# Prologue loads, bias transpose, gather order and four-engine interleaving reworked in the pipelined recommendation-head kernel

A Trainium2 kernel in raw Bass, reviewed for correctness before it was run.

## The reference

~~~python
import numpy as np
import jax
import jax.numpy as jnp
def _softmax(x, axis=-1):
    return jax.nn.softmax(x, axis=axis)
def _gelu(x):
    return jax.nn.gelu(x, approximate=True)
def _silu(x):
    return jax.nn.silu(x)
def _sigmoid(x):
    return jax.nn.sigmoid(x)
def _layernorm(x, axis=-1, eps=1e-05):
    m = jnp.mean(x, axis=axis, keepdims=True)
    v = jnp.var(x, axis=axis, keepdims=True)
    return (x - m) / jnp.sqrt(v + eps)
def _scatter_add(tgt, idx, src, axis=0):
    return tgt.at[idx].add(src)
def _segment_sum(src, seg, n):
    return jax.ops.segment_sum(src, seg, n)
kernel_name = 'mk_rec_standalone_d1_rec_r8_ae1365'
def setup_inputs(seed: int=0):
    np.random.seed(seed)
    _w = jnp.asarray
    def _rec_inputs():
        import jax
        import jax.numpy as jnp
        _rk = jax.random.key(seed)
        r_interactions = jnp.stack([jax.random.randint(jax.random.fold_in(jax.random.fold_in(_rk, 1), 0), (2048,), 1, 9997, jnp.int32), jax.random.randint(jax.random.fold_in(jax.random.fold_in(_rk, 1), 1), (2048,), 7, 1250, jnp.int32)], axis=1)
        return r_interactions
    r_interactions = _rec_inputs()
    def _L0_rec_setup():
        import jax, jax.numpy as jnp
        import numpy as np
        NUM_USERS = 12500
        NUM_ITEMS = 1250
        USER_DIM = 32
        ITEM_DIM = 32
        H1 = 128
        H2 = 128
        BATCH = 512
        key = jax.random.key(seed)
        ks = jax.random.split(key, 10)
        interactions = jax.random.randint(ks[0], (BATCH, 2), 0, NUM_ITEMS, dtype=jnp.int64)
        users_emb_w = jax.random.normal(ks[1], (NUM_USERS, USER_DIM), dtype=jnp.float32)
        items_emb_w = jax.random.normal(ks[2], (NUM_ITEMS, ITEM_DIM), dtype=jnp.float32)
        d_in = USER_DIM + ITEM_DIM
        w1 = jax.random.normal(ks[3], (H1, d_in), dtype=jnp.float32) / np.sqrt(d_in)
        b1 = jnp.zeros((H1,), dtype=jnp.float32)
        w2 = jax.random.normal(ks[4], (H2, H1), dtype=jnp.float32) / np.sqrt(H1)
        b2 = jnp.zeros((H2,), dtype=jnp.float32)
        head_in = NUM_ITEMS + H2
        w_head = jax.random.normal(ks[5], (NUM_ITEMS, head_in), dtype=jnp.float32) / np.sqrt(head_in)
        b_head = jnp.zeros((NUM_ITEMS,), dtype=jnp.float32)
        return {'interactions': interactions, 'users_emb_w': users_emb_w, 'items_emb_w': items_emb_w, 'w1': w1, 'b1': b1, 'w2': w2, 'b2': b2, 'w_head': w_head, 'b_head': b_head}
    _L0_rec_all = _L0_rec_setup()
    _L0_rec_in = {k: v for k, v in _L0_rec_all.items() if k in ('users_emb_w', 'items_emb_w', 'w1', 'b1', 'w2', 'b2', 'w_head', 'b_head')}
    del _L0_rec_all
    return {'r_interactions': r_interactions, 'L0_rec_users_emb_w': _L0_rec_in['users_emb_w'], 'L0_rec_items_emb_w': _L0_rec_in['items_emb_w'], 'L0_rec_w1': _L0_rec_in['w1'], 'L0_rec_b1': _L0_rec_in['b1'], 'L0_rec_w2': _L0_rec_in['w2'], 'L0_rec_b2': _L0_rec_in['b2'], 'L0_rec_w_head': _L0_rec_in['w_head'], 'L0_rec_b_head': _L0_rec_in['b_head']}
def reference(r_interactions, L0_rec_users_emb_w, L0_rec_items_emb_w, L0_rec_w1, L0_rec_b1, L0_rec_w2, L0_rec_b2, L0_rec_w_head, L0_rec_b_head):
    import jax
    import jax.numpy as jnp
    def _L0_rec_ref(interactions, users_emb_w, items_emb_w, w1, b1, w2, b2, w_head, b_head):
        import jax, jax.numpy as jnp
        import numpy as np
        NUM_USERS = 12500
        NUM_ITEMS = 1250
        USER_DIM = 32
        ITEM_DIM = 32
        H1 = 128
        H2 = 128
        BATCH = 512
        users = interactions[:, 0]
        items = interactions[:, 1]
        all_embed = jnp.concatenate([users_emb_w[users], items_emb_w[items]], axis=1)
        h = jax.nn.relu(all_embed @ w1.T + b1)
        h = jax.nn.relu(h @ w2.T + b2)
        cross = jax.nn.one_hot(items, NUM_ITEMS, dtype=h.dtype)
        head_in = jnp.concatenate([cross, h], axis=1)
        return jax.nn.sigmoid(head_in @ w_head.T + b_head)
    y = _L0_rec_ref(r_interactions, L0_rec_users_emb_w, L0_rec_items_emb_w, L0_rec_w1, L0_rec_b1, L0_rec_w2, L0_rec_b2, L0_rec_w_head, L0_rec_b_head)
    return y
_drawn_inputs = setup_inputs
def setup_inputs(seed=0):
    import zlib
    import numpy as np
    out = dict(_drawn_inputs(seed))
    spreads = {'L0_rec_b1': (0.0, 0.8), 'L0_rec_b2': (0.0, 0.762), 'L0_rec_b_head': (0.0, 0.1)}
    factors = {}
    for name, (base, spread) in spreads.items():
        noise = np.random.default_rng([zlib.crc32(name.encode()), seed]).standard_normal(out[name].shape)
        drawn = base * np.exp(spread * noise) if base else spread * noise
        out[name] = jnp.asarray(drawn.astype(out[name].dtype))
    for name, factor in factors.items():
        out[name] = (out[name] * factor).astype(out[name].dtype)
    return out
~~~

## The kernel before

This version passed the check below.

~~~python
from contextlib import ExitStack
import concourse.bass as bass
from concourse import mybir
P = 128
BANK = 512
SLOTS = 2
IN_FLIGHT = 4
WARM = 6
HALVED = tuple(range(1, 14))
STORED_WHOLE = (9, 10, 11)
ALU = mybir.AluOpType
ACT = mybir.ActivationFunctionType
F32 = mybir.dt.float32
F32R = mybir.dt.float32r
I32 = mybir.dt.int32
def rec_head_kernel(nc, pairs, user_rows, item_rows, w1T, b1, w2T, b2, w_hiddenT, b_head, out):
    B = pairs.shape[0]
    UD = user_rows.shape[1]
    K1, H1 = w1T.shape
    H2, N = w_hiddenT.shape
    ID = K1 - UD
    ITEM_ROW = ID + N
    ROW = UD + ITEM_ROW
    TILES = B // P
    LAST = TILES - 1
    BP = 10
    BC = N // BP
    chunks = [(c, min(BANK, N - c)) for c in range(0, N, BANK)]
    halves = [(0, N // 2), (N // 2, N - N // 2)]
    BANKS = len(chunks)
    SPARE = BANKS * BANK - P
    parts = [halves if t in HALVED else chunks for t in range(TILES)]
    stores = [[(0, N)] if t in STORED_WHOLE else parts[t] for t in range(TILES)]
    def parts_until(t):
        return sum(len(p) for p in parts[:t + 1])
    def banks_until(t):
        return sum(BANKS for u in range(t + 1) if u not in HALVED)
    assert B % P == 0 and H1 == P and H2 == P and 2 * K1 == P and item_rows.shape[1] == ITEM_ROW
    assert BP * BC == N and TILES > IN_FLIGHT and SPARE >= N and LAST % 2 == 1
    assert all(parts_until(t) == 2 * t + 3 for t in range(LAST - 1))
    pairs_v = pairs.rearrange("(p t) c -> p (t c)", p=P)
    out_v = out.rearrange("(p t) n -> p (t n)", p=P)
    bias_v = b_head.rearrange("(p c) -> p c", p=BP)
    with ExitStack() as ctx:
        def sb(name, shape, dt):
            return ctx.enter_context(nc.sbuf_tensor(name, shape, dt))
        def psum(name, shape, dt):
            return ctx.enter_context(nc.psum_tensor(name, shape, dt))
        def sem(name):
            return ctx.enter_context(nc.semaphore(name))
        rows = sb("rows", [P, TILES * ROW], F32)
        idx = sb("idx", [P, TILES * 2], I32)
        ident = sb("ident", [P, P], F32)
        w1T_f = sb("w1T_f", [2 * K1, H1], F32)
        w1T_hi = sb("w1T_hi", [2 * K1, H1], F32R)
        w1T_lo = sb("w1T_lo", [2 * K1, H1], F32R)
        w2T_sb = sb("w2T_sb", [H1, H2], F32)
        b1_sb = sb("b1_sb", [H1, 1], F32)
        b2_sb = sb("b2_sb", [H2, 1], F32)
        w_hid_f = sb("w_hid_f", [H2, N], F32)
        w_hid_hi = sb("w_hid_hi", [H2, N], F32R)
        w_hid_lo = sb("w_hid_lo", [H2, N], F32R)
        bias_f = sb("bias_f", [BP, BC], F32)
        bias_hi = sb("bias_hi", [BP, BC], F32R)
        bias_lo = sb("bias_lo", [BP, BC], F32R)
        bias_parts = sb("bias_parts", [P, N], F32R)
        bias_sel = sb("bias_sel", [P, P], F32R)
        warm = sb("warm", [P, 1], F32)
        warm_pe = sb("warm_pe", [P, BANK], F32)
        emb = sb("emb", [P, 2 * K1], F32)
        embT = sb("embT", [2 * K1, P], F32R)
        h1T = sb("h1T", [H1, P], F32)
        h2T_f = sb("h2T_f", [H2, P], F32)
        h2T_hi = [sb(f"h2T_hi{s}", [H2, P], F32R) for s in range(SLOTS)]
        h2T_lo = [sb(f"h2T_lo{s}", [H2, P], F32R) for s in range(SLOTS)]
        acc = [psum(f"acc{s}", [P, BANKS * BANK], F32) for s in range(SLOTS)]
        ps_x = psum("ps_x", [P, BANK], F32)
        ps_h = psum("ps_h", [P, BANK], F32)
        s_idx = sem("s_idx")
        s_w1 = sem("s_w1")
        s_w2 = sem("s_w2")
        s_b12 = sem("s_b12")
        s_hidden = sem("s_hidden")
        s_bhead = sem("s_bhead")
        s_rows = [sem(f"s_rows{t}") for t in range(TILES)]
        s_zero = sem("s_zero")
        s_ident = sem("s_ident")
        s_const = sem("s_const")
        s_warm_pe = sem("s_warm_pe")
        s_hid_hi = sem("s_hid_hi")
        s_hid_f = sem("s_hid_f")
        s_hid_lo = sem("s_hid_lo")
        s_bias_split = sem("s_bias_split")
        s_bias_row = sem("s_bias_row")
        s_w1_parts = sem("s_w1_parts")
        s_emb_hi = sem("s_emb_hi")
        s_emb = sem("s_emb")
        s_xT = sem("s_xT")
        s_embT = sem("s_embT")
        s_l1 = sem("s_l1")
        s_h1 = sem("s_h1")
        s_l2 = sem("s_l2")
        s_h2_hi = sem("s_h2_hi")
        s_h2 = sem("s_h2")
        s_h2_lo = sem("s_h2_lo")
        s_acc = sem("s_acc")
        s_sum = sem("s_sum")
        s_prob = sem("s_prob")
        s_out = sem("s_out")
        s_bank_acc = sem("s_bank_acc")
        def second_layer(t):
            return acc[1][:, SPARE:SPARE + P] if t == 0 else ps_h[:, P:2 * P]
        def embedding(t):
            return rows[:, t * ROW:t * ROW + K1]
        def logits(t, c=0, n=N):
            return rows[:, t * ROW + K1 + c:t * ROW + K1 + c + n]
        block = ctx.enter_context(nc.Block())
        @block.sync
        def _(sp):
            sp.dma_start(idx[:], pairs_v).then_inc(s_idx, 16)
            sp.dma_start(bias_f[:], bias_v).then_inc(s_bhead, 16)
            for half in range(2):
                sp.dma_start(w1T_f[half * K1:(half + 1) * K1, :], w1T).then_inc(s_w1, 16)
            sp.dma_start(w2T_sb[:], w2T).then_inc(s_w2, 16)
            sp.wait_ge(s_const, 3)
            sp.wait_ge(s_bias_split, 2)
            for r, part in enumerate((bias_hi, bias_lo)):
                sp.dma_start(bias_parts[r:r + 1, :].bitcast(F32).rearrange("a (p c) -> a p c", p=BP),
                             part[:].bitcast(F32)).then_inc(s_bias_row, 16)
            for t in range(TILES):
                for i, (c, n) in enumerate(stores[t][:-1] if t == LAST else stores[t]):
                    sp.wait_ge(s_prob, parts_until(t) if t in STORED_WHOLE else parts_until(t - 1) + i + 1)
                    sp.dma_start(out_v[:, t * N + c:t * N + c + n], logits(t, c, n)).then_inc(s_out, 16)
            sp.wait_ge(s_out, 16 * sum(len(s) for s in stores))
        @block.gpsimd
        def _(pool):
            nc.gpsimd.memset(ident[:], 0.0).then_inc(s_zero, 1)
            pool.wait_ge(s_zero, 1)
            nc.gpsimd.affine_select(out=ident[:], in_=ident[:], compare_op=ALU.not_equal, fill=1.0, base=0,
                                    pattern=[[-1, P]], channel_multiplier=1).then_inc(s_ident, 1)
            pool.wait_ge(s_idx, 16)
            for t in range(TILES):
                if t >= IN_FLIGHT:
                    pool.wait_ge(s_rows[t - IN_FLIGHT], 32)
                at = t * ROW
                nc.gpsimd.indirect_dma_start(
                    out=rows[:, at + UD:at + ROW], out_offset=None, in_=item_rows,
                    in_offset=bass.IndirectOffsetOnAxis(ap=idx[:, 2 * t + 1:2 * t + 2], axis=0),
                ).then_inc(s_rows[t], 16)
                nc.gpsimd.indirect_dma_start(
                    out=rows[:, at:at + UD], out_offset=None, in_=user_rows,
                    in_offset=bass.IndirectOffsetOnAxis(ap=idx[:, 2 * t:2 * t + 1], axis=0),
                ).then_inc(s_rows[t], 16)
        @block.vector
        def _(dve):
            nc.vector.memset(warm_pe[:], 0.0).then_inc(s_warm_pe, 1)
            nc.vector.memset(warm[:], 0.0).then_inc(s_const, 1)
            nc.vector.memset(bias_sel[:].bitcast(F32), 0.0).then_inc(s_const, 1)
            nc.vector.memset(bias_parts[:].bitcast(F32), 0.0).then_inc(s_const, 1)
            dve.wait_ge(s_const, 3)
            nc.vector.memset(bias_sel[0:2, :].bitcast(F32), 1.0).then_inc(s_const, 1)
            dve.wait_ge(s_bhead, 16)
            nc.vector.tensor_copy(bias_hi[:], bias_f[:]).then_inc(s_bias_split, 1)
            dve.wait_ge(s_bias_split, 1)
            nc.vector.tensor_tensor(bias_lo[:], bias_f[:], bias_hi[:].bitcast(F32),
                                    ALU.subtract).then_inc(s_bias_split, 1)
            dve.wait_ge(s_w1, 32)
            nc.vector.tensor_copy(w1T_hi[:], w1T_f[:]).then_inc(s_w1_parts, 1)
            dve.wait_ge(s_w1_parts, 1)
            nc.vector.tensor_tensor(w1T_lo[:], w1T_f[:], w1T_hi[:].bitcast(F32), ALU.subtract).then_inc(s_w1_parts, 1)
            def split_hidden(i):
                c, n = chunks[i]
                dve.wait_ge(s_hid_hi, i + 1)
                dve.wait_ge(s_hid_f, i + 1)
                nc.vector.tensor_tensor(w_hid_lo[:, c:c + n], acc[1][:, c:c + n], w_hid_hi[:, c:c + n].bitcast(F32),
                                        ALU.subtract).then_inc(s_hid_lo, 1)
            def split_emb(t):
                dve.wait_ge(s_rows[t], 32)
                if t >= 1:
                    dve.wait_ge(s_xT, t)
                nc.vector.tensor_copy(emb[:, 0:K1].bitcast(F32R), embedding(t)).then_inc(s_emb_hi, 1)
                dve.wait_ge(s_emb_hi, t + 1)
                nc.vector.tensor_tensor(emb[:, K1:2 * K1], embedding(t), emb[:, 0:K1], ALU.subtract).then_inc(s_emb, 1)
            def copy_embT(t):
                dve.wait_ge(s_xT, t + 1)
                nc.vector.tensor_copy(embT[:], ps_x[:, 0:P]).then_inc(s_embT, 1)
            def split_h2(t):
                dve.wait_ge(s_h2, t + 1)
                nc.vector.tensor_tensor(h2T_lo[t % SLOTS][:], h2T_f[:], h2T_hi[t % SLOTS][:].bitcast(F32),
                                        ALU.subtract).then_inc(s_h2_lo, 1)
            def add_rows(t):
                for i in range(len(parts[t])):
                    add_part(t, i)
            def add_part(t, i):
                c, n = parts[t][i]
                if t in HALVED:
                    dve.wait_ge(s_acc, t)
                else:
                    dve.wait_ge(s_bank_acc, banks_until(t - 1) + i + 1)
                nc.vector.tensor_tensor(logits(t, c, n), acc[t % SLOTS][:, c:c + n], logits(t, c, n),
                                        ALU.add).then_inc(s_sum, 1)
            split_hidden(0)
            split_hidden(1)
            split_emb(0)
            split_hidden(2)
            copy_embT(0)
            split_emb(1)
            copy_embT(1)
            split_h2(0)
            split_emb(2)
            add_part(0, 0)
            copy_embT(2)
            split_h2(1)
            add_part(0, 1)
            add_part(0, 2)
            split_emb(3)
            copy_embT(3)
            for t in range(2, LAST - 1):
                add_part(t - 1, 0)
                if t + 2 < TILES:
                    split_emb(t + 2)
                split_h2(t)
                add_part(t - 1, 1)
                if t + 2 < TILES:
                    copy_embT(t + 2)
            split_h2(LAST - 1)
            add_rows(LAST - 2)
            add_part(LAST - 1, 0)
            split_h2(LAST)
            add_part(LAST - 1, 1)
            add_part(LAST - 1, 2)
            add_rows(LAST)
        @block.scalar
        def _(act):
            act.dma_start(b1_sb[:], b1.rearrange("(p a) -> p a", a=1)).then_inc(s_b12, 16)
            act.dma_start(b2_sb[:], b2.rearrange("(p a) -> p a", a=1)).then_inc(s_b12, 16)
            act.dma_start(w_hid_f[:], w_hiddenT).then_inc(s_hidden, 16)
            act.wait_ge(s_const, 1)
            nc.scalar.activation(warm[:], warm[:], ACT.Sigmoid)
            act.wait_ge(s_hidden, 16)
            for c, n in chunks:
                nc.scalar.activation(w_hid_hi[:, c:c + n], w_hid_f[:, c:c + n], ACT.Copy).then_inc(s_hid_hi, 1)
                nc.scalar.activation(acc[1][:, c:c + n], w_hid_f[:, c:c + n], ACT.Copy).then_inc(s_hid_f, 1)
            def relu_1(t):
                act.wait_ge(s_l1, t + 1)
                nc.scalar.activation(h1T[:], ps_h[:, 0:P], ACT.Relu, bias=b1_sb[:]).then_inc(s_h1, 1)
            def relu_2(t):
                act.wait_ge(s_l2, t + 1)
                nc.scalar.activation(h2T_hi[t % SLOTS][:], second_layer(t), ACT.Relu,
                                     bias=b2_sb[:]).then_inc(s_h2_hi, 1)
                if t >= 1:
                    act.wait_ge(s_h2_lo, t)
                nc.scalar.activation(h2T_f[:], second_layer(t), ACT.Relu, bias=b2_sb[:]).then_inc(s_h2, 1)
            def sigmoid(t, i):
                c, n = parts[t][i]
                act.wait_ge(s_sum, parts_until(t - 1) + i + 1)
                nc.scalar.activation(logits(t, c, n), logits(t, c, n), ACT.Sigmoid).then_inc(s_prob, 1)
            act.wait_ge(s_b12, 32)
            relu_1(0)
            relu_2(0)
            relu_1(1)
            relu_2(1)
            sigmoid(0, 0)
            relu_1(2)
            sigmoid(0, 1)
            relu_2(2)
            sigmoid(0, 2)
            for t in range(2, LAST):
                relu_1(t + 1)
                sigmoid(t - 1, 0)
                relu_2(t + 1)
                sigmoid(t - 1, 1)
            for t in range(LAST - 1, TILES):
                for i in range(len(parts[t])):
                    sigmoid(t, i)
            c, n = parts[LAST][-1]
            act.wait_ge(s_prob, parts_until(LAST))
            act.dma_start(out_v[:, LAST * N + c:LAST * N + c + n], logits(LAST, c, n)).then_inc(s_out, 16)
        @block.tensor
        def _(pe):
            def transpose(t):
                pe.wait_ge(s_emb, t + 1)
                nc.tensor.transpose(ps_x[:, 0:P], emb[:], ident[:]).then_inc(s_xT, 1)
            def layer_1(t):
                pe.wait_ge(s_embT, t + 1)
                nc.tensor.matmul(ps_h[:, 0:P], w1T_hi[:], embT[:], start=True, stop=False)
                nc.tensor.matmul(ps_h[:, 0:P], w1T_lo[:], embT[:], start=False, stop=True).then_inc(s_l1, 1)
            def next_layer_1(t):
                pe.wait_ge(s_h2, t)
                layer_1(t)
            def layer_2(t, sums=second_layer(1)):
                pe.wait_ge(s_h1, t + 1)
                nc.tensor.matmul(sums, w2T_sb[:], h1T[:], start=True, stop=True).then_inc(s_l2, 1)
            def one_pass(s, h, w, first, end, banks=chunks):
                for c, n in banks:
                    last = nc.tensor.matmul(acc[s][:, c:c + n], h, w[:, c:c + n], start=first, stop=end)
                return last
            def bias_pass(t, banks=chunks):
                if t == 1:
                    pe.wait_ge(s_hid_lo, BANKS)
                one_pass(t, bias_sel[:], bias_parts, True, False, banks)
            def hi_pass(t, s):
                pe.wait_ge(s_h2_hi, t + 1)
                one_pass(s, h2T_hi[s][:], w_hid_hi, False, False)
            def hi_lo_pass(s):
                one_pass(s, h2T_hi[s][:], w_hid_lo, False, False)
            def lo_pass(t, s):
                pe.wait_ge(s_h2_lo, t + 1)
                one_pass(s, h2T_lo[s][:], w_hid_hi, False, True).then_inc(s_acc, 1)
            def bank_head(t, i):
                s = t % SLOTS
                c, n = chunks[i]
                if t >= SLOTS:
                    pe.wait_ge(s_sum, parts_until(t - SLOTS))
                    nc.tensor.matmul(acc[s][:, c:c + n], bias_sel[:], bias_parts[:, c:c + n], start=True, stop=False)
                pe.wait_ge(s_h2_hi, t + 1)
                nc.tensor.matmul(acc[s][:, c:c + n], h2T_hi[s][:], w_hid_hi[:, c:c + n], start=False, stop=False)
                nc.tensor.matmul(acc[s][:, c:c + n], h2T_hi[s][:], w_hid_lo[:, c:c + n], start=False, stop=False)
                pe.wait_ge(s_h2_lo, t + 1)
                nc.tensor.matmul(acc[s][:, c:c + n], h2T_lo[s][:], w_hid_hi[:, c:c + n],
                                 start=False, stop=True).then_inc(s_bank_acc, 1)
            pe.wait_ge(s_warm_pe, 1)
            for _ in range(WARM):
                nc.tensor.matmul(ps_x[:], warm_pe[:, 0:P], warm_pe[:], start=True, stop=True)
            pe.wait_ge(s_ident, 1)
            transpose(0)
            pe.wait_ge(s_w1_parts, 2)
            pe.wait_ge(s_const, 4)
            pe.wait_ge(s_bias_row, 32)
            bias_pass(0)
            layer_1(0)
            bias_pass(1, chunks[:-1])
            pe.wait_ge(s_w2, 16)
            layer_2(0, second_layer(0))
            transpose(1)
            pe.wait_ge(s_h1, 1)
            layer_1(1)
            bank_head(0, 0)
            layer_2(1)
            bank_head(0, 1)
            transpose(2)
            bias_pass(1, chunks[-1:])
            bank_head(0, 2)
            def small_beside_head(t, s):
                next_layer_1(t + 1)
                hi_pass(t, s)
                hi_lo_pass(s)
                layer_2(t + 1)
                transpose(t + 2)
                lo_pass(t, s)
            small_beside_head(1, 1)
            with pe.Fori(1, LAST // 2) as i:
                for s in range(SLOTS):
                    t = 2 * i + s
                    pe.wait_ge(s_sum, 4 * i + (2 * s - 1))
                    one_pass(s, bias_sel[:], bias_parts, True, False)
                    small_beside_head(t, s)
            next_layer_1(LAST)
            bank_head(LAST - 1, 0)
            layer_2(LAST)
            bank_head(LAST - 1, 1)
            bank_head(LAST - 1, 2)
            bank_head(LAST, 0)
            bank_head(LAST, 1)
            bank_head(LAST, 2)
def kernel(r_interactions, L0_rec_users_emb_w, L0_rec_items_emb_w, L0_rec_w1, L0_rec_b1, L0_rec_w2, L0_rec_b2,
           L0_rec_w_head, L0_rec_b_head):
    import numpy as np
    import concourse.bacc as bacc
    from concourse.bass_utils import run_bass_kernel_spmd
    n_items = L0_rec_w_head.shape[0]
    head = np.asarray(L0_rec_w_head)
    arrays = {
        "pairs": np.asarray(r_interactions),
        "user_rows": np.asarray(L0_rec_users_emb_w),
        "item_rows": np.concatenate([np.asarray(L0_rec_items_emb_w), head[:, :n_items].T], axis=1),
        "w1T": np.asarray(L0_rec_w1).T,
        "b1": np.asarray(L0_rec_b1),
        "w2T": np.asarray(L0_rec_w2).T,
        "b2": np.asarray(L0_rec_b2),
        "w_hiddenT": head[:, n_items:].T,
        "b_head": np.asarray(L0_rec_b_head),
    }
    arrays = {name: np.ascontiguousarray(a) for name, a in arrays.items()}
    nc = bacc.Bacc("TRN2", target_bir_lowering=False, num_devices=1)
    args = [nc.dram_tensor(name, a.shape, mybir.dt.from_np(a.dtype), kind="ExternalInput").ap()
            for name, a in arrays.items()]
    args.append(nc.dram_tensor("probs", (r_interactions.shape[0], n_items), F32, kind="ExternalOutput").ap())
    rec_head_kernel(nc, *args)
    r = run_bass_kernel_spmd(nc, [arrays], core_ids=[0])
    return r.results[0]["probs"]
~~~

## The change

The change shortens the start of the kernel and tightens its steady loop. The setup loads are spread over three queues. `b1` and `b2` arrive as two contiguous rows that TensorE transposes into per-partition columns. The warm-up matmuls move to `acc[0]`, and tile 0's second layer moves into a free part of `ps_x`. From tile 3 on, each item gather is issued one tile early, and the PE, DVE and ACT streams are reordered so that the small layers hide between the head passes.

~~~diff
--- before.py
+++ after.py
@@ -4,11 +4,13 @@
 P = 128
 BANK = 512
 SLOTS = 2
 IN_FLIGHT = 4
-WARM = 6
+WARM = 3
+WARM_SHORT = (4, 3)
 HALVED = tuple(range(1, 14))
 STORED_WHOLE = (9, 10, 11)
+ITEM_FIRST = 3
 ALU = mybir.AluOpType
 ACT = mybir.ActivationFunctionType
 F32 = mybir.dt.float32
 F32R = mybir.dt.float32r
@@ -27,17 +29,16 @@
     BC = N // BP
     chunks = [(c, min(BANK, N - c)) for c in range(0, N, BANK)]
     halves = [(0, N // 2), (N // 2, N - N // 2)]
     BANKS = len(chunks)
-    SPARE = BANKS * BANK - P
     parts = [halves if t in HALVED else chunks for t in range(TILES)]
     stores = [[(0, N)] if t in STORED_WHOLE else parts[t] for t in range(TILES)]
     def parts_until(t):
         return sum(len(p) for p in parts[:t + 1])
     def banks_until(t):
         return sum(BANKS for u in range(t + 1) if u not in HALVED)
     assert B % P == 0 and H1 == P and H2 == P and 2 * K1 == P and item_rows.shape[1] == ITEM_ROW
-    assert BP * BC == N and TILES > IN_FLIGHT and SPARE >= N and LAST % 2 == 1
+    assert BP * BC == N and TILES > IN_FLIGHT and LAST % 2 == 1
     assert all(parts_until(t) == 2 * t + 3 for t in range(LAST - 1))
     pairs_v = pairs.rearrange("(p t) c -> p (t c)", p=P)
     out_v = out.rearrange("(p t) n -> p (t n)", p=P)
     bias_v = b_head.rearrange("(p c) -> p c", p=BP)
@@ -54,10 +55,10 @@
         w1T_f = sb("w1T_f", [2 * K1, H1], F32)
         w1T_hi = sb("w1T_hi", [2 * K1, H1], F32R)
         w1T_lo = sb("w1T_lo", [2 * K1, H1], F32R)
         w2T_sb = sb("w2T_sb", [H1, H2], F32)
-        b1_sb = sb("b1_sb", [H1, 1], F32)
-        b2_sb = sb("b2_sb", [H2, 1], F32)
+        b12_rows = sb("b12_rows", [2, P], F32)
+        b12_sb = sb("b12_sb", [P, 2], F32)
         w_hid_f = sb("w_hid_f", [H2, N], F32)
         w_hid_hi = sb("w_hid_hi", [H2, N], F32R)
         w_hid_lo = sb("w_hid_lo", [H2, N], F32R)
         bias_f = sb("bias_f", [BP, BC], F32)
@@ -79,8 +80,10 @@
         s_idx = sem("s_idx")
         s_w1 = sem("s_w1")
         s_w2 = sem("s_w2")
         s_b12 = sem("s_b12")
+        s_b12_T = sem("s_b12_T")
+        s_b12_sb = sem("s_b12_sb")
         s_hidden = sem("s_hidden")
         s_bhead = sem("s_bhead")
         s_rows = [sem(f"s_rows{t}") for t in range(TILES)]
         s_zero = sem("s_zero")
@@ -108,20 +111,18 @@
         s_prob = sem("s_prob")
         s_out = sem("s_out")
         s_bank_acc = sem("s_bank_acc")
         def second_layer(t):
-            return acc[1][:, SPARE:SPARE + P] if t == 0 else ps_h[:, P:2 * P]
+            return (ps_x if t == 0 else ps_h)[:, P:2 * P]
         def embedding(t):
             return rows[:, t * ROW:t * ROW + K1]
         def logits(t, c=0, n=N):
             return rows[:, t * ROW + K1 + c:t * ROW + K1 + c + n]
         block = ctx.enter_context(nc.Block())
         @block.sync
         def _(sp):
             sp.dma_start(idx[:], pairs_v).then_inc(s_idx, 16)
-            sp.dma_start(bias_f[:], bias_v).then_inc(s_bhead, 16)
-            for half in range(2):
-                sp.dma_start(w1T_f[half * K1:(half + 1) * K1, :], w1T).then_inc(s_w1, 16)
+            sp.dma_start(w1T_f[0:K1, :], w1T).then_inc(s_w1, 16)
             sp.dma_start(w2T_sb[:], w2T).then_inc(s_w2, 16)
             sp.wait_ge(s_const, 3)
             sp.wait_ge(s_bias_split, 2)
             for r, part in enumerate((bias_hi, bias_lo)):
@@ -133,27 +134,36 @@
                     sp.dma_start(out_v[:, t * N + c:t * N + c + n], logits(t, c, n)).then_inc(s_out, 16)
             sp.wait_ge(s_out, 16 * sum(len(s) for s in stores))
         @block.gpsimd
         def _(pool):
-            nc.gpsimd.memset(ident[:], 0.0).then_inc(s_zero, 1)
+            pool.dma_start(w_hid_f[:], w_hiddenT).then_inc(s_hidden, 16)
             pool.wait_ge(s_zero, 1)
             nc.gpsimd.affine_select(out=ident[:], in_=ident[:], compare_op=ALU.not_equal, fill=1.0, base=0,
                                     pattern=[[-1, P]], channel_multiplier=1).then_inc(s_ident, 1)
             pool.wait_ge(s_idx, 16)
-            for t in range(TILES):
+            def item_gather(t):
                 if t >= IN_FLIGHT:
                     pool.wait_ge(s_rows[t - IN_FLIGHT], 32)
                 at = t * ROW
                 nc.gpsimd.indirect_dma_start(
                     out=rows[:, at + UD:at + ROW], out_offset=None, in_=item_rows,
                     in_offset=bass.IndirectOffsetOnAxis(ap=idx[:, 2 * t + 1:2 * t + 2], axis=0),
                 ).then_inc(s_rows[t], 16)
+            def user_gather(t):
+                at = t * ROW
                 nc.gpsimd.indirect_dma_start(
                     out=rows[:, at:at + UD], out_offset=None, in_=user_rows,
                     in_offset=bass.IndirectOffsetOnAxis(ap=idx[:, 2 * t:2 * t + 1], axis=0),
                 ).then_inc(s_rows[t], 16)
+            for t in range(TILES):
+                if t < ITEM_FIRST:
+                    item_gather(t)
+                if t + 1 >= ITEM_FIRST and t < LAST:
+                    item_gather(t + 1)
+                user_gather(t)
         @block.vector
         def _(dve):
+            nc.vector.memset(ident[:], 0.0).then_inc(s_zero, 1)
             nc.vector.memset(warm_pe[:], 0.0).then_inc(s_warm_pe, 1)
             nc.vector.memset(warm[:], 0.0).then_inc(s_const, 1)
             nc.vector.memset(bias_sel[:].bitcast(F32), 0.0).then_inc(s_const, 1)
             nc.vector.memset(bias_parts[:].bitcast(F32), 0.0).then_inc(s_const, 1)
@@ -163,8 +173,10 @@
             nc.vector.tensor_copy(bias_hi[:], bias_f[:]).then_inc(s_bias_split, 1)
             dve.wait_ge(s_bias_split, 1)
             nc.vector.tensor_tensor(bias_lo[:], bias_f[:], bias_hi[:].bitcast(F32),
                                     ALU.subtract).then_inc(s_bias_split, 1)
+            dve.wait_ge(s_b12_T, 1)
+            nc.vector.tensor_copy(b12_sb[:], ps_h[:, 0:2]).then_inc(s_b12_sb, 1)
             dve.wait_ge(s_w1, 32)
             nc.vector.tensor_copy(w1T_hi[:], w1T_f[:]).then_inc(s_w1_parts, 1)
             dve.wait_ge(s_w1_parts, 1)
             nc.vector.tensor_tensor(w1T_lo[:], w1T_f[:], w1T_hi[:].bitcast(F32), ALU.subtract).then_inc(s_w1_parts, 1)
@@ -199,76 +211,81 @@
                     dve.wait_ge(s_bank_acc, banks_until(t - 1) + i + 1)
                 nc.vector.tensor_tensor(logits(t, c, n), acc[t % SLOTS][:, c:c + n], logits(t, c, n),
                                         ALU.add).then_inc(s_sum, 1)
             split_hidden(0)
+            split_emb(0)
+            copy_embT(0)
             split_hidden(1)
-            split_emb(0)
             split_hidden(2)
-            copy_embT(0)
             split_emb(1)
+            split_h2(0)
             copy_embT(1)
-            split_h2(0)
+            add_part(0, 0)
+            add_part(0, 1)
             split_emb(2)
-            add_part(0, 0)
+            split_h2(1)
             copy_embT(2)
-            split_h2(1)
-            add_part(0, 1)
             add_part(0, 2)
             split_emb(3)
-            copy_embT(3)
             for t in range(2, LAST - 1):
+                copy_embT(t + 1)
                 add_part(t - 1, 0)
-                if t + 2 < TILES:
-                    split_emb(t + 2)
                 split_h2(t)
                 add_part(t - 1, 1)
-                if t + 2 < TILES:
-                    copy_embT(t + 2)
+                split_emb(t + 2)
+            copy_embT(LAST)
+            add_part(LAST - 2, 0)
             split_h2(LAST - 1)
-            add_rows(LAST - 2)
+            add_part(LAST - 2, 1)
             add_part(LAST - 1, 0)
             split_h2(LAST)
             add_part(LAST - 1, 1)
             add_part(LAST - 1, 2)
             add_rows(LAST)
         @block.scalar
         def _(act):
-            act.dma_start(b1_sb[:], b1.rearrange("(p a) -> p a", a=1)).then_inc(s_b12, 16)
-            act.dma_start(b2_sb[:], b2.rearrange("(p a) -> p a", a=1)).then_inc(s_b12, 16)
-            act.dma_start(w_hid_f[:], w_hiddenT).then_inc(s_hidden, 16)
+            act.dma_start(w1T_f[K1:2 * K1, :], w1T).then_inc(s_w1, 16)
+            act.dma_start(bias_f[:], bias_v).then_inc(s_bhead, 16)
+            act.dma_start(b12_rows[0:1, :], b1.rearrange("(a p) -> a p", a=1)).then_inc(s_b12, 16)
+            act.dma_start(b12_rows[1:2, :], b2.rearrange("(a p) -> a p", a=1)).then_inc(s_b12, 16)
             act.wait_ge(s_const, 1)
             nc.scalar.activation(warm[:], warm[:], ACT.Sigmoid)
             act.wait_ge(s_hidden, 16)
             for c, n in chunks:
                 nc.scalar.activation(w_hid_hi[:, c:c + n], w_hid_f[:, c:c + n], ACT.Copy).then_inc(s_hid_hi, 1)
                 nc.scalar.activation(acc[1][:, c:c + n], w_hid_f[:, c:c + n], ACT.Copy).then_inc(s_hid_f, 1)
             def relu_1(t):
                 act.wait_ge(s_l1, t + 1)
-                nc.scalar.activation(h1T[:], ps_h[:, 0:P], ACT.Relu, bias=b1_sb[:]).then_inc(s_h1, 1)
+                nc.scalar.activation(h1T[:], ps_h[:, 0:P], ACT.Relu, bias=b12_sb[:, 0:1]).then_inc(s_h1, 1)
             def relu_2(t):
                 act.wait_ge(s_l2, t + 1)
                 nc.scalar.activation(h2T_hi[t % SLOTS][:], second_layer(t), ACT.Relu,
-                                     bias=b2_sb[:]).then_inc(s_h2_hi, 1)
+                                     bias=b12_sb[:, 1:2]).then_inc(s_h2_hi, 1)
                 if t >= 1:
                     act.wait_ge(s_h2_lo, t)
-                nc.scalar.activation(h2T_f[:], second_layer(t), ACT.Relu, bias=b2_sb[:]).then_inc(s_h2, 1)
+                nc.scalar.activation(h2T_f[:], second_layer(t), ACT.Relu, bias=b12_sb[:, 1:2]).then_inc(s_h2, 1)
             def sigmoid(t, i):
                 c, n = parts[t][i]
                 act.wait_ge(s_sum, parts_until(t - 1) + i + 1)
                 nc.scalar.activation(logits(t, c, n), logits(t, c, n), ACT.Sigmoid).then_inc(s_prob, 1)
-            act.wait_ge(s_b12, 32)
+            act.wait_ge(s_b12_sb, 1)
             relu_1(0)
             relu_2(0)
             relu_1(1)
+            sigmoid(0, 0)
             relu_2(1)
-            sigmoid(0, 0)
+            sigmoid(0, 1)
             relu_1(2)
-            sigmoid(0, 1)
+            sigmoid(0, 2)
             relu_2(2)
-            sigmoid(0, 2)
-            for t in range(2, LAST):
+            for t in range(2, LAST - 2):
+                sigmoid(t - 1, 0)
                 relu_1(t + 1)
+                sigmoid(t - 1, 1)
+                relu_2(t + 1)
+            for t in (LAST - 2, LAST - 1):
                 sigmoid(t - 1, 0)
+                relu_1(t + 1)
                 relu_2(t + 1)
                 sigmoid(t - 1, 1)
             for t in range(LAST - 1, TILES):
                 for i in range(len(parts[t])):
@@ -306,60 +323,85 @@
                 one_pass(s, h2T_hi[s][:], w_hid_lo, False, False)
             def lo_pass(t, s):
                 pe.wait_ge(s_h2_lo, t + 1)
                 one_pass(s, h2T_lo[s][:], w_hid_hi, False, True).then_inc(s_acc, 1)
-            def bank_head(t, i):
+            def bank_bias(t, i):
                 s = t % SLOTS
                 c, n = chunks[i]
-                if t >= SLOTS:
-                    pe.wait_ge(s_sum, parts_until(t - SLOTS))
-                    nc.tensor.matmul(acc[s][:, c:c + n], bias_sel[:], bias_parts[:, c:c + n], start=True, stop=False)
+                pe.wait_ge(s_sum, parts_until(t - SLOTS))
+                nc.tensor.matmul(acc[s][:, c:c + n], bias_sel[:], bias_parts[:, c:c + n], start=True, stop=False)
+            def bank_hi(t, i):
+                s = t % SLOTS
+                c, n = chunks[i]
                 pe.wait_ge(s_h2_hi, t + 1)
                 nc.tensor.matmul(acc[s][:, c:c + n], h2T_hi[s][:], w_hid_hi[:, c:c + n], start=False, stop=False)
+                if t == 0:
+                    pe.wait_ge(s_hid_lo, i + 1)
                 nc.tensor.matmul(acc[s][:, c:c + n], h2T_hi[s][:], w_hid_lo[:, c:c + n], start=False, stop=False)
+            def bank_lo(t, i):
+                s = t % SLOTS
+                c, n = chunks[i]
                 pe.wait_ge(s_h2_lo, t + 1)
                 nc.tensor.matmul(acc[s][:, c:c + n], h2T_lo[s][:], w_hid_hi[:, c:c + n],
                                  start=False, stop=True).then_inc(s_bank_acc, 1)
+            def bank_head(t, i):
+                if t >= SLOTS:
+                    bank_bias(t, i)
+                bank_hi(t, i)
+                bank_lo(t, i)
+            def warm_up(count, cols):
+                for _ in range(count):
+                    nc.tensor.matmul(acc[0][:, 0:cols], warm_pe[:, 0:P], warm_pe[:, 0:cols], start=True, stop=True)
             pe.wait_ge(s_warm_pe, 1)
-            for _ in range(WARM):
-                nc.tensor.matmul(ps_x[:], warm_pe[:, 0:P], warm_pe[:], start=True, stop=True)
+            warm_up(WARM, BANK)
             pe.wait_ge(s_ident, 1)
+            pe.wait_ge(s_b12, 32)
+            nc.tensor.transpose(ps_h[:, 0:2], b12_rows[:], ident[0:2, 0:2]).then_inc(s_b12_T, 1)
+            for bank, count in enumerate(WARM_SHORT):
+                pe.wait_ge(s_hid_hi, bank + 1)
+                warm_up(count, P)
             transpose(0)
-            pe.wait_ge(s_w1_parts, 2)
             pe.wait_ge(s_const, 4)
             pe.wait_ge(s_bias_row, 32)
+            one_pass(0, bias_sel[:], bias_parts, True, True, chunks[:-1])
+            pe.wait_ge(s_w1_parts, 2)
+            layer_1(0)
             bias_pass(0)
-            layer_1(0)
-            bias_pass(1, chunks[:-1])
             pe.wait_ge(s_w2, 16)
             layer_2(0, second_layer(0))
+            bias_pass(1)
+            bank_hi(0, 0)
+            pe.wait_ge(s_h2, 1)
             transpose(1)
-            pe.wait_ge(s_h1, 1)
+            bank_lo(0, 0)
+            bank_hi(0, 1)
             layer_1(1)
-            bank_head(0, 0)
+            bank_lo(0, 1)
+            bank_hi(0, 2)
+            bank_lo(0, 2)
             layer_2(1)
-            bank_head(0, 1)
+            hi_pass(1, 1)
             transpose(2)
-            bias_pass(1, chunks[-1:])
-            bank_head(0, 2)
-            def small_beside_head(t, s):
-                next_layer_1(t + 1)
-                hi_pass(t, s)
-                hi_lo_pass(s)
-                layer_2(t + 1)
-                transpose(t + 2)
-                lo_pass(t, s)
-            small_beside_head(1, 1)
+            hi_lo_pass(1)
+            next_layer_1(2)
+            lo_pass(1, 1)
+            layer_2(2)
+            transpose(3)
             with pe.Fori(1, LAST // 2) as i:
                 for s in range(SLOTS):
                     t = 2 * i + s
                     pe.wait_ge(s_sum, 4 * i + (2 * s - 1))
                     one_pass(s, bias_sel[:], bias_parts, True, False)
-                    small_beside_head(t, s)
+                    hi_pass(t, s)
+                    next_layer_1(t + 1)
+                    hi_lo_pass(s)
+                    layer_2(t + 1)
+                    transpose(t + 2)
+                    lo_pass(t, s)
+            bank_head(LAST - 1, 0)
             next_layer_1(LAST)
-            bank_head(LAST - 1, 0)
+            bank_head(LAST - 1, 1)
             layer_2(LAST)
-            bank_head(LAST - 1, 1)
             bank_head(LAST - 1, 2)
             bank_head(LAST, 0)
             bank_head(LAST, 1)
             bank_head(LAST, 2)
~~~

## The check

The check is the build for the chip, then a run in the instruction-level simulator with its race detector on. The run must end, and the outputs must be finite and agree with the reference within bounds. The ways it can end:

A. it passes
B. a data race: two accesses to the same memory (SBUF, PSUM or DRAM) that nothing orders, a PSUM bank conflict among them
C. a semaphore race: a wait that different increments can meet, or an increment or clear that is not ordered with a wait and can change what the wait sees
D. deadlock or hang: instructions wait on each other for ever, whether the build finds the cycle, the simulator stops, or the run times out
E. NaN or inf turns up in an output or on the way
F. wrong values: finite, but they differ from the reference by more than the check allows
G. a read of memory that was never written or still holds another tile's data, or an access out of bounds
H. the build refuses the kernel: no space, an operand or instruction that the hardware rules do not allow, or a check of the builder such as low-precision accumulation
I. the chip stops the program with an error

## The review, before the run

The streams were followed with 16 tiles, `LAST` = 15 and `parts_until(t)` = 2t+3 up to t = 13, then 32 and 35.

**`ps_h`, which now also carries the biases.** PE writes `ps_h[:, 0:2]` after `s_ident` and `s_b12` ≥ 32. DVE copies it to `b12_sb` after `s_b12_T`. `layer_1(0)` overwrites it only after `s_w1_parts` ≥ 2 and `s_embT` ≥ 1, both raised later in DVE order than the copy. ACT waits on `s_b12_sb` before it uses either bias column. The shapes fit: [2,128] in, a [2,2] identity, [128,2] out, all fp32.

**`ps_x`, the least obvious reuse.** `layer_2(0)` writes `ps_x[:, P:2P]`. DVE's `copy_embT(0)` read the same bank earlier, and `layer_1(0)` waited for it through `s_embT`. ACT then reads the region twice in `relu_2(0)`. `transpose(1)` writes the same bank, and the new `pe.wait_ge(s_h2, 1)` holds it until both reads are done. `layer_1(1)` needs no `s_h2` wait, because tile 0's second layer is not in `ps_h` and `relu_1(0)` was covered by `s_h1` ≥ 1.

**`acc`.** Warm-up writes to `acc[0]` have no reader, and `bias_pass(0)` restarts all three banks with `start=True`. `bias_pass(1)` waits `s_hid_lo` ≥ 3, so ACT's staging copy in `acc[1]` has been consumed. In the loop, `4 * i + (2 * s - 1)` equals 2t−1 = `parts_until(t-2)`. The tail waits for 27 and 29, which are `parts_until(12)` and `parts_until(13)`. DVE reads tile 0, 14 and 15 banks one at a time while PE writes other banks. The PSUM page of the Trainium skill makes bank and quadrant the collision unit, and that separation holds here.

**Reordered single buffers.**
- `embT`: `copy_embT(t+1)` waits for `transpose(t+1)`, which follows `layer_1(t)` everywhere, prologue included.
- `emb`: `split_emb(t)` waits `s_xT` ≥ t.
- `h1T`: `relu_1(t+1)` waits on `layer_1(t+1)`, which follows `layer_2(t)`.
- `h2T_hi` and `h2T_lo`: tile t+1's writes depend on `layer_2(t+1)`, issued after every pass of tile t−1. `s_h2_lo` covers DVE's read of `h2T_hi` and the rewrite of `h2T_f`.
- `ps_h` in the loop: `next_layer_1` waits for `s_h2`, and `layer_2` waits for `s_h1`.

**Deadlock.**
- Prologue: DVE places `split_h2(1)` before `copy_embT(2)`. It needs `relu_2(1)`, hence `layer_2(1)` and `sigmoid(0,0)`, which needs only `add_part(0,0)`. All of these precede PE's need for `s_embT` 3.
- Trip t: `layer_2(t+1)` needs `relu_1(t+1)`, which sits behind `sigmoid(t-1,0)`. That needs `add_part(t-1,0)` and so `s_acc` = t−1, already raised. `transpose(t+2)` needs `split_emb(t+2)`, behind `split_h2(t)`, and `s_h2` = t+1 has been reached.
- Tail: `split_h2(15)` needs `layer_2(15)`, which follows only `bank_head(14,1)`. No cycle exists.

**Semaphore totals.** `s_w1` reaches 32 from two queues and is waited for in full. `s_b12` and every `s_rows[t]` are also waited for at 32. The DMA page requires the full increment before data counts as landed, and these waits do that. `s_sum` and `s_prob` still rise in tile and part order to 35, so the store waits stay valid.

**Gathers.** The order is i0 u0 i1 u1 i2 i3 u2 i4 u3 … i15 u14 u15. Each tile is gathered once on each side. The `IN_FLIGHT` wait for t−4 always names gathers already issued.

**Setup and numerics.** `ident` is zeroed on DVE, `s_zero` gates the Pool select, and `s_ident` gates every transpose. `warm` still gives the first `s_const` increment. The arithmetic is unchanged, and fp32 transposes write their input uncast. No reference to `SPARE`, `b1_sb` or `b2_sb` remains.

The place deserving least trust is the prologue's sharing of `ps_x` and `ps_h`. Each pair there is ordered by a quoted wait. The two-row transpose is a new instruction form.

Chances: A 90%, B 4%, C 1%, D 1%, E 0.5%, F 1%, G 0.5%, H 2%, I 0%.

Forecast: A.

## The result

The version passed the check. It also gave the right result on a Trainium2 chip.

## Which parts matter

Each of these was run through the same check:

- the change without its part at lines 262 to 361 (from `relu_2(1)`) of the kernel before: deadlocked ("DeadlockException: Deadlock detected! / simulate(): machine quiescent with 10 timeline(s) still parked — deadlock: /   core 0 I-252: parked on SemWait { wait: SyncWait { sync_type: semaphore, id: 104, ant_name: Some("s_b12_T"), wait_mode: sem_ge_imm, wait_value: Some(1), wait_reg: None }, receive_overhead_ns: 7 }")

## Why

The version ended with correct outputs in the simulator, race detector on, and was also right on a chip. Each slip below marked "not run" is argued from the code.

**The bias transpose and its wait.** The one reduced run bears on this place. It put back the old ACT tail and the old PE stream but kept the new DVE stream. DVE's `dve.wait_ge(s_b12_T, 1)` stands after the `bias_lo` subtraction and before `dve.wait_ge(s_w1, 32)`. The only increment is on PE's `nc.tensor.transpose(ps_h[:, 0:2], b12_rows[:], ident[0:2, 0:2])`, which the old PE stream lacks. Nothing was left to satisfy the wait, and the tool named exactly that semaphore. This is a missing producer, not a cycle of orders.

In the full version, PE reaches the transpose after `s_warm_pe`, `s_ident` and `s_b12` ≥ 32, none of which needs anything after DVE's wait. `layer_1(0)` later overwrites `ps_h`. It waits for `s_w1_parts` ≥ 2 and `s_embT` ≥ 1, both raised after the copy into `b12_sb` in DVE order.

**`ps_x` shared by two producers.** Tile 0's second layer sits in `ps_x[:, P:2 * P]`, and `relu_2(0)` reads it twice. `bank_hi(0, 0)` waits for `s_h2_hi` ≥ 1, which covers the first read, and for `s_hid_lo` ≥ 1, which covers neither. `pe.wait_ge(s_h2, 1)` before `transpose(1)` covers the second. Without it, PE could write that bank while ACT reads it (not run); the Trainium skill's PSUM page makes bank and quadrant the collision unit.

**`acc[1]` used as staging.** ACT copies the fp32 weights there and DVE subtracts from it. `bias_pass(1)` overwrites it only after `pe.wait_ge(s_hid_lo, BANKS)`. DVE now runs `split_emb(0)` and `copy_embT(0)` between the splits. That closes no cycle, because of the `s_hid_hi` increments `transpose(0)` needs just the first two, which come from ACT copies that wait for no DVE split.

**The loop order.** In the body for tile t, PE runs `transpose(t + 2)` before `lo_pass(t, s)`. DVE runs `split_emb(t + 2)` after `add_part(t - 1, 1)`, which waits for `s_acc` ≥ t−1, already raised by the previous tile. Had `split_emb(t + 2)` followed `add_part(t, 0)`, DVE would wait for `s_acc` ≥ t from a `lo_pass` that stands behind the transpose on PE: a cycle (not run).

**Reusing the accumulators.** The loop waits for `s_sum` ≥ `4 * i + (2 * s - 1)`. With t = 2i + s this is 2t−1, the parts through tile t−2, whose `acc` slot is about to be restarted. A value one lower would not by itself cover DVE's last read of that tile. In this order, though, PE has already waited through `transpose(t + 1)` for `split_emb(t + 1)`, which stands behind that read on DVE (not run).

**Single buffers.** `transpose(t + 1)` always follows `layer_1(t)` on PE, so `copy_embT(t + 1)` cannot overwrite `embT` early. `layer_2(t + 1)` follows `lo_pass(t - 1, …)`, or tile 0's `bank_lo` calls, so the two `h2T` slots are free when rewritten.

**Gathers.** From t = 3 on, `item_gather(t + 1)` waits for `s_rows[t - 3]` ≥ 32, and both gathers of tile t−3 were issued earlier on the same queue. A lead of four tiles would wait for a `user_gather` placed below it (not run).

The evidence does not settle whether the reordering gains time, or whether any single wait is strictly needed. The reduced run stopped in the prologue, so it says nothing about the loop or the tail.

## On a chip

A simulator pass is no proof for the chip; the PSUM page says that engines which meet on silicon in one PSUM bank and quadrant raise an error and spoil data. Here the chip run gave the right result, which speaks for that run and is no proof for every timing. This rests on the PSUM skill page and the stated chip result.

## The review in hindsight

The forecast was right. Two steps decided it. One was the pairing of the `ps_x` reuse with "the new `pe.wait_ge(s_h2, 1)`", which covers both reads by `relu_2(0)`. The other was the chain for `ps_h`: "DVE copies it to `b12_sb` after `s_b12_T`". The reduced run confirms that this wait depends on the PE transpose.

One new dependency was left untraced. The deadlock section never follows the warm-up's `pe.wait_ge(s_hid_hi, bank + 1)`, which puts PE's `transpose(0)` behind ACT. DVE's `copy_embT(0)` waits for that transpose before `split_hidden(1)`. It closes safely, because ACT's weight copies wait only for `s_const` and `s_hidden`, but the review did not show it.

The throwaway `one_pass(0, bias_sel[:], bias_parts, True, True, chunks[:-1])` was covered only by the general remark that `bias_pass(0)` restarts the banks.

## What to carry to other kernels

When a setup step moves to another engine, find the instructions that raise each new semaphore and check that they stand ahead of anything depending on the waiter; the run without the PE part stopped on just such a wait. When a small result moves into a shared PSUM bank, look for every read of it, and check that the next write to that bank waits for all of them. The Trainium skill's PSUM page gives bank and quadrant, not address, as the unit to guard.
